# A change to a kernel

A Trainium2 kernel in Tile. Each change is traced through the code before it is run; then its result is given, and at the end why.

## The reference

~~~python
import numpy as np
import jax
import jax.numpy as jnp
def _softmax(x, axis=-1):
    return jax.nn.softmax(x, axis=axis)
def _gelu(x):
    return jax.nn.gelu(x, approximate=True)
def _silu(x):
    return jax.nn.silu(x)
def _sigmoid(x):
    return jax.nn.sigmoid(x)
def _layernorm(x, axis=-1, eps=1e-05):
    m = jnp.mean(x, axis=axis, keepdims=True)
    v = jnp.var(x, axis=axis, keepdims=True)
    return (x - m) / jnp.sqrt(v + eps)
def _scatter_add(tgt, idx, src, axis=0):
    return tgt.at[idx].add(src)
def _segment_sum(src, seg, n):
    return jax.ops.segment_sum(src, seg, n)
kernel_name = 'mk_adaln_d1_jaxref_r4_bd6188'
def setup_inputs(seed: int=0):
    np.random.seed(seed)
    _w = jnp.asarray
    def _L0_attn_setup():
        import jax, jax.numpy as jnp
        import numpy as np
        D_MODEL = 256
        N_HEADS = 16
        SEQ_LEN = 512
        BATCH = 4
        D_HEAD = D_MODEL // N_HEADS
        key = jax.random.key(seed)
        ks = jax.random.split(key, 5)
        s = 1.0 / np.sqrt(D_MODEL)
        x = jax.random.normal(ks[0], (BATCH, SEQ_LEN, D_MODEL), dtype=jnp.float32)
        W_qkv = jax.random.uniform(ks[1], (3 * D_MODEL, D_MODEL), jnp.float32, -s, s)
        b_qkv = jax.random.uniform(ks[2], (3 * D_MODEL,), jnp.float32, -s, s)
        W_o = jax.random.uniform(ks[3], (D_MODEL, D_MODEL), jnp.float32, -s, s)
        b_o = jax.random.uniform(ks[4], (D_MODEL,), jnp.float32, -s, s)
        return {'x': x, 'W_qkv': W_qkv, 'b_qkv': b_qkv, 'W_o': W_o, 'b_o': b_o}
    _L0_attn_in = _L0_attn_setup()
    def _L0_ffn_setup():
        import jax, jax.numpy as jnp
        import numpy as np
        D_MODEL, D_FF, N_EXPERTS, TOP_K = (256, 512, 8, 2)
        B, S = (2, 512)
        key = jax.random.key(seed)
        k1, k2, k3, k4 = jax.random.split(key, 4)
        scale = 0.02
        return {'x': jax.random.normal(k1, (B, S, D_MODEL), dtype=jnp.float32), 'gate_w': jax.random.normal(k2, (D_MODEL, N_EXPERTS), dtype=jnp.float32) * scale, 'w1': jax.random.normal(k3, (N_EXPERTS, D_MODEL, D_FF), dtype=jnp.float32) * scale, 'w2': jax.random.normal(k4, (N_EXPERTS, D_FF, D_MODEL), dtype=jnp.float32) * scale}
    _L0_ffn_in = _L0_ffn_setup()
    _L0_c = _w((lambda *s: np.random.randn(*s).astype(np.float32) * 0.05)(4, 256))
    _L0_wmod = _w((lambda *s: np.random.randn(*s).astype(np.float32) * 0.05)(256, 6 * 256) * 256 ** (-0.5))
    _d = {'L0_attn_x': _L0_attn_in['x'], 'L0_attn_W_qkv': _L0_attn_in['W_qkv'], 'L0_attn_b_qkv': _L0_attn_in['b_qkv'], 'L0_attn_W_o': _L0_attn_in['W_o'], 'L0_attn_b_o': _L0_attn_in['b_o'], 'L0_ffn_gate_w': _L0_ffn_in['gate_w'], 'L0_ffn_w1': _L0_ffn_in['w1'], 'L0_ffn_w2': _L0_ffn_in['w2'], 'L0_c': _L0_c, 'L0_wmod': _L0_wmod}
    _x0 = _d['L0_attn_x']
    _d['L0_attn_x'] = jax.random.normal(jax.random.fold_in(jax.random.key(seed), 1), (4, 1024, 256), dtype=_x0.dtype)
    del _x0
    return _d
def reference(L0_attn_x, L0_attn_W_qkv, L0_attn_b_qkv, L0_attn_W_o, L0_attn_b_o, L0_ffn_gate_w, L0_ffn_w1, L0_ffn_w2, L0_c, L0_wmod):
    def _L0_attn_ref(x, W_qkv, b_qkv, W_o, b_o):
        import jax, jax.numpy as jnp
        import numpy as np
        D_MODEL = 256
        N_HEADS = 16
        SEQ_LEN = 512
        BATCH = 4
        D_HEAD = D_MODEL // N_HEADS
        b, t, d = x.shape
        qkv = x @ W_qkv.T + b_qkv
        qkv = qkv.reshape(b, t, 3, N_HEADS, D_HEAD)
        Q, K, V = jnp.moveaxis(qkv, 2, 0)
        Q = Q.transpose(0, 2, 1, 3)
        K = K.transpose(0, 2, 1, 3)
        V = V.transpose(0, 2, 1, 3)
        scores = jnp.einsum('bhqd,bhkd->bhqk', Q, K) / np.sqrt(D_HEAD)
        causal = jnp.triu(jnp.full((t, t), -jnp.inf, dtype=scores.dtype), k=1)
        attn = jax.nn.softmax(scores + causal, axis=-1)
        O = jnp.einsum('bhqk,bhkd->bhqd', attn, V)
        O = O.transpose(0, 2, 1, 3).reshape(b, t, d)
        return O @ W_o.T + b_o
    def _L0_ffn_ref(x, gate_w, w1, w2):
        import jax, jax.numpy as jnp
        import numpy as np
        D_MODEL, D_FF, N_EXPERTS, TOP_K = (256, 512, 8, 2)
        B, S = (2, 512)
        router_logits = jnp.einsum('bsd,de->bse', x, gate_w)
        top_logits, top_idx = jax.lax.top_k(router_logits, TOP_K)
        top_w = jax.nn.softmax(top_logits, axis=-1)
        combine = jnp.sum(jax.nn.one_hot(top_idx, N_EXPERTS, dtype=x.dtype) * top_w[..., None], axis=-2)
        h = jax.nn.silu(jnp.einsum('bsd,edf->ebsf', x, w1))
        y = jnp.einsum('ebsf,efd->ebsd', h, w2)
        out = jnp.einsum('ebsd,bse->bsd', y, combine)
        return out
    x = L0_attn_x
    mod = (_silu(L0_c) @ L0_wmod).reshape(L0_c.shape[0], 6, 1, -1)
    sa, ca, ga, sb, cb, gb = (mod[:, 0], mod[:, 1], mod[:, 2], mod[:, 3], mod[:, 4], mod[:, 5])
    ga = (2 * (ga >= 0) - 1) * jnp.maximum(jnp.abs(ga), 0.25)
    gb = (2 * (gb >= 0) - 1) * jnp.maximum(jnp.abs(gb), 0.25)
    h = _layernorm(x, axis=-1) * (1 + ca) + sa
    x = x + ga * _L0_attn_ref(h, L0_attn_W_qkv, L0_attn_b_qkv, L0_attn_W_o, L0_attn_b_o)
    h = _layernorm(x, axis=-1) * (1 + cb) + sb
    x = x + gb * _L0_ffn_ref(h, L0_ffn_gate_w, L0_ffn_w1, L0_ffn_w2)
    return x
_drawn_inputs = setup_inputs
def setup_inputs(seed=0):
    import zlib
    import numpy as np
    out = dict(_drawn_inputs(seed))
    spreads = {}
    factors = {'L0_attn_W_qkv': 7.467,
     'L0_attn_b_qkv': 8.0,
     'L0_attn_W_o': 5.903,
     'L0_attn_b_o': 21.513,
     'L0_ffn_gate_w': 4.912,
     'L0_ffn_w1': 4.274,
     'L0_ffn_w2': 4.233,
     'L0_c': 3.062,
     'L0_wmod': 3.011}
    for name, (base, spread) in spreads.items():
        noise = np.random.default_rng([zlib.crc32(name.encode()), seed]).standard_normal(out[name].shape)
        drawn = base * np.exp(spread * noise) if base else spread * noise
        out[name] = jnp.asarray(drawn.astype(out[name].dtype))
    for name, factor in factors.items():
        out[name] = (out[name] * factor).astype(out[name].dtype)
    return out
~~~

## The kernel

This version passes the check below. Parts that the changes do not touch are left out, as marked.

~~~python
from collections import deque
from contextlib import ExitStack
import concourse.bass as bass
import concourse.tile as tile
from concourse import mybir
from concourse.masks import make_identity
from concourse._compat import with_exitstack
F32 = mybir.dt.float32
I32 = mybir.dt.int32
AF = mybir.ActivationFunctionType
ALU = mybir.AluOpType
AX = mybir.AxisListType
PSUM = bass.MemoryType.PSUM
DRAM = bass.MemoryType.DRAM
P = 128
D = 256
NDC = D // P
H = 16
DH = D // H
HW = 32
NQD = H * HW // P
E = 8
FF = 512
NFC = FF // P
BLK = 256
RW = D + 2
EPS = 1e-5
MASKED = -3.0e38
SCALE = 1.0 / DH**0.5
def layer_norm_stats(nc, pool, x_b, eps, tag):
    nt = x_b.shape[1]
    mv = pool.tile([P, nt, 2], F32, tag=f"mv{tag}", name=f"mv{tag}")
    for t in range(nt):
        st = pool.tile([P, 6], F32, tag=f"st{tag}", name=f"st{tag}")
        nc.vector.bn_stats(st, x_b[:, t, :])
        nc.vector.bn_aggr(mv[:, t, :], st)
    ve = pool.tile([P, nt], F32, tag=f"ve{tag}", name=f"ve{tag}")
    nc.vector.tensor_scalar(ve, mv[:, :, 1], EPS, None, ALU.add)
    rs = pool.tile([P, nt], F32, tag=f"rs{tag}", name=f"rs{tag}")
    nc.scalar.activation(rs, mv[:, :, 1], AF.Sqrt, bias=eps)
    nc.vector.reciprocal(rs, rs)
    nw = pool.tile([P, nt], F32, tag=f"nw{tag}", name=f"nw{tag}")
    nc.vector.tensor_tensor(nw, rs, rs, ALU.mult)
    nc.vector.tensor_tensor(nw, nw, ve, ALU.mult)
    nc.vector.tensor_scalar(nw, nw, -0.5, 1.5, ALU.mult, ALU.add)
    nc.vector.tensor_tensor(rs, rs, nw, ALU.mult)
    return mv, rs
def normalized(nc, pool, x_b, mv, rs, half, tag):
    xn = pool.tile([P, 4, D], F32, tag=f"xn{tag}", name=f"xn{tag}")
    for i in range(4):
        t = 4 * half + i
        nc.vector.tensor_scalar(
            xn[:, i, :], x_b[:, t, :], mv[:, t, 0:1], rs[:, t : t + 1], ALU.subtract, ALU.mult
        )
    return xn
def transposed(nc, ps, xn, dc, ident, out, scale, bias):
    for i in range(4):
        nc.tensor.transpose(ps[:, i * P : (i + 1) * P], xn[:, i, dc * P : (dc + 1) * P], ident)
    nc.scalar.activation(out, ps, AF.Identity, bias=bias, scale=scale)
@with_exitstack
def adaln_block_kernel(
    ctx: ExitStack,
    tc: tile.TileContext,
    x: bass.AP,
    wq: bass.AP,
    wk: bass.AP,
    wv: bass.AP,
    bq: bass.AP,
    bk: bass.AP,
    bv: bass.AP,
    wo: bass.AP,
    cT: bass.AP,
    wmod: bass.AP,
    gate_w: bass.AP,
    w1: bass.AP,
    w2: bass.AP,
    out: bass.AP,
):
    nc = tc.nc
    B, T, _ = x.shape
    NT = T // P
    NH = T // 512
    NTOK = B * T
    NB = (2 * NTOK - E) // BLK + E
    EARLY = -(-(2 * (NTOK - T) - E * (BLK - 1)) // BLK)
    ROWS = NTOK + BLK
    JUNK = E * ROWS
    const = ctx.enter_context(tc.tile_pool(name="const", bufs=1))
    xpool = ctx.enter_context(tc.tile_pool(name="xpool", bufs=1))
    dram = ctx.enter_context(tc.tile_pool(name="dram", bufs=1, space=DRAM))
    slots = dram.tile([JUNK + BLK, RW], F32, name="slots")
    results = dram.tile([2 * NTOK, D], F32, name="results")
    blank = dram.tile([BLK, RW], F32, name="blank")
    mods = dram.tile([B, 4, D], F32, name="mods")
    def ctile(shape, name, dtype=F32):
        return const.tile(shape, dtype, tag=name, name=name)
    xs = [xpool.tile([P, NT, D], F32, tag=f"x{b}", name=f"x{b}") for b in range(B)]
    x_view = x.rearrange("b (t p) d -> b p t d", p=P)
    out_view = out.rearrange("b (t p) d -> b p t d", p=P)
    for h in range(2):
        nc.sync.dma_start(out=xs[0][:, 4 * h : 4 * h + 4, :], in_=x_view[0, :, 4 * h : 4 * h + 4, :])
    ident = ctile([P, P], "ident")
    make_identity(nc, ident)
    extra = ctile([P, 1], "extra")
    nc.gpsimd.memset(extra, 0.0)
    for j in range(4):
        nc.gpsimd.affine_select(
            out=extra, in_=extra, compare_op=ALU.not_equal, fill=-1.0, base=-HW * j - DH,
            pattern=[[0, 1]], channel_multiplier=1,
        )
    kmask = ctile([P, P], "kmask")
    nc.gpsimd.memset(kmask, 0.0)
    nc.gpsimd.affine_select(
        out=kmask, in_=kmask, compare_op=ALU.is_ge, fill=MASKED, base=0, pattern=[[1, P]],
        channel_multiplier=-1,
    )
    cmask = ctile([P, 512], "cmask")
    nc.gpsimd.memset(cmask, 0.0)
    nc.gpsimd.affine_select(
        out=cmask[:, 512 - P : 512], in_=cmask[:, 512 - P : 512], compare_op=ALU.is_ge, fill=MASKED,
        base=0, pattern=[[-1, P]], channel_multiplier=1,
    )
    lower, upto = ctile([P, E, E], "lower"), ctile([P, E, E], "upto")
    for mask, op in ((lower, ALU.is_gt), (upto, ALU.is_ge)):
        nc.gpsimd.memset(mask, 1.0)
        nc.gpsimd.affine_select(
            out=mask, in_=mask, compare_op=op, fill=0.0, base=0,
            pattern=[[1, E], [-1, E]], channel_multiplier=0,
        )
    before, ones = ctile([P, P], "before"), ctile([P, P], "ones")
    nc.gpsimd.memset(ones, 1.0)
    nc.gpsimd.memset(before, 1.0)
    nc.gpsimd.affine_select(
        out=before, in_=before, compare_op=ALU.is_gt, fill=0.0, base=0,
        pattern=[[1, P]], channel_multiplier=-1,
    )
    def counted(pattern, name, base=0, channel=0):
        shape = [P, *(n for _, n in pattern)]
        i = ctile(shape, name + "_i", I32)
        nc.gpsimd.iota(i, pattern=pattern, base=base, channel_multiplier=channel)
        f = ctile(shape, name)
        nc.gpsimd.tensor_copy(f, i)
        return i, f
    goes = [counted([[T, B], [1, NT]], f"goes{k}", k * NTOK, NT)[0] for k in range(2)]
    ebase = counted([[ROWS, E]], "ebase")[1]
    steps = counted([[BLK, NTOK // BLK]], "steps")[1]
    blocks = counted([[1, NB - EARLY]], "blocks")[1]
    tables = [ctile([P, 2, n], f"table{i}", I32) for i, n in enumerate((EARLY, NB - EARLY))]
    blank_at = ctile([P, E], "blank_at", I32)
    taken = ctile([P, E + 1], "taken")
    cumt = ctile([P, NT + 1, E], "cumt")
    nc.gpsimd.memset(cumt, 0.0)
    eps = ctile([P, 1], "eps")
# ... lines 154 to 159 left out
    with tc.tile_pool(name="setup", bufs=1) as sp, tc.tile_pool(name="setup2", bufs=2) as sp2, tc.tile_pool(
        name="setup_ps", bufs=2, space=PSUM
    ) as sps:
        sc = sp.tile([P, NDC, B], F32, name="sc")
        nc.scalar.dma_start(out=sc, in_=cT.rearrange("(c p) b -> p c b", p=P))
        wm = sp.tile([P, NDC, 6 * D], F32, name="wm")
        nc.scalar.dma_start(out=wm, in_=wmod.rearrange("(c p) n -> p c n", p=P))
        for w, w_s in ((wq, wq_s), (wk, wk_s)):
            padded = sp2.tile([P, NDC, H, HW], F32, name="padded")
            nc.sync.dma_start(out=padded, in_=w.rearrange("(c p) (h w) -> p c h w", p=P, w=HW))
            nc.gpsimd.tensor_copy(w_s.rearrange("p c (h d) -> p c h d", d=DH), padded[:, :, :, 0:DH])
        nc.scalar.activation(sc, sc, AF.Silu)
        ps_m = sps.tile([P, 4, B], F32, name="ps_m")
# ... lines 173 to 178 left out
        nc.vector.tensor_copy(modT, ps_m)
        nc.vector.tensor_scalar(scale1[:, 0:2, :], modT[:, 2:4, :], 1.0, None, ALU.add)
        rest = sp.tile([B, 4, D], F32, name="rest")
        for n in range(2):
            ps_g = sps.tile([B, 512], F32, name="ps_g")
# ... lines 184 to 189 left out
        rows = sp.tile([B, 4, D], F32, name="rows")
        g = rest[:, 0:4:3, :]
        sg = sp.tile([B, 2, D], F32, name="sg")
        nc.gpsimd.tensor_scalar(sg, g, 0.0, 2.0, ALU.is_ge, ALU.mult)
        nc.vector.scalar_tensor_tensor(g, g, -1.0, g, ALU.mult, ALU.max)
        nc.vector.tensor_scalar(g, g, 0.25, None, ALU.max)
        nc.vector.scalar_tensor_tensor(rows[:, 0:2, :], sg, -1.0, g, ALU.add, ALU.mult)
        nc.gpsimd.tensor_scalar(rows[:, 2, :], rest[:, 2, :], 1.0, None, ALU.add)
        nc.gpsimd.tensor_copy(rows[:, 3, :], rest[:, 1, :])
        nc.scalar.dma_start(out=mods, in_=rows)
    with tc.tile_pool(name="fill", bufs=1) as fp:
        fill = fp.tile([P, BLK // P, RW], F32, name="fill")
        nc.gpsimd.memset(fill, 0.0)
        nc.gpsimd.iota(
            fill[:, :, D].bitcast(I32), pattern=[[0, BLK // P]], base=2 * NTOK, channel_multiplier=0
        )
        for rows in (blank, slots[JUNK : JUNK + BLK, :]):
            nc.scalar.dma_start(out=rows.rearrange("(p j) d -> p j d", p=P), in_=fill)
    rp = ctx.enter_context(tc.tile_pool(name="rp", bufs=1))
    route = {}
    def tmp(name, shape, dtype=F32):
        return rp.tile(shape, dtype, tag=name, name=name)
    def apart(inst, group, others, reason):
        for o in others:
            tc.declare_no_dep(inst, group=o, reason=reason)
        tc.add_to_no_dep_group(group, inst)
    def route_pieces(b, misc):
        def begin():
            route["md"] = tmp("md", [P, 2, D])
            for k in range(2):
                nc.sync.dma_start(out=route["md"][:, k, :], in_=mods[b, 2 + k, :].partition_broadcast(P))
            route["hr"] = tmp("hr", [P, NT, RW])
            route["lg"] = tmp("lg", [P, NT, E])
            route["ln"] = layer_norm_stats(nc, rp, xs[b], eps, "b")
        def rows(half):
            def run():
                mv, rs = route["ln"]
                for i in range(4):
                    t = 4 * half + i
                    row = route["hr"][:, t, 0:D]
                    nc.vector.scalar_tensor_tensor(
                        row, xs[b][:, t, :], mv[:, t, 0:1], route["md"][:, 0, :], ALU.subtract, ALU.mult
                    )
                    nc.vector.scalar_tensor_tensor(
                        row, row, rs[:, t : t + 1], route["md"][:, 1, :], ALU.mult, ALU.add
                    )
            return run
        def turned(half, dc):
            def run():
                if dc == 0:
                    route["h2T"] = tmp("h2T", [P, NDC, 512])
                ps = misc()
                for i in range(4):
                    nc.tensor.transpose(
                        ps[:, i * P : (i + 1) * P], route["hr"][:, 4 * half + i, dc * P : (dc + 1) * P], ident
                    )
                nc.scalar.copy(route["h2T"][:, dc, :], ps)
            return run
        def logits(half):
            def run():
                ps = misc()
                for i in range(4):
                    for dc in range(NDC):
                        nc.tensor.matmul(
                            ps[:, i * E : (i + 1) * E], route["h2T"][:, dc, i * P : (i + 1) * P], gw[:, dc, :],
                            start=(dc == 0), stop=(dc == NDC - 1),
                        )
                nc.vector.tensor_copy(
                    route["lg"][:, 4 * half : 4 * half + 4, :],
                    ps[:, 0 : 4 * E].rearrange("p (i e) -> p i e", e=E),
                )
            return run
        def choose():
            lg = route["lg"]
            other = lg.unsqueeze(2).to_broadcast([P, NT, E, E])
            own = lg.unsqueeze(3).to_broadcast([P, NT, E, E])
            gt, eq = tmp("gt", [P, NT, E, E]), tmp("eq", [P, NT, E, E])
            nc.vector.tensor_tensor(gt, other, own, ALU.is_gt)
            nc.vector.tensor_tensor(eq, other, own, ALU.is_equal)
            nc.vector.tensor_tensor(eq, eq, lower.unsqueeze(1).to_broadcast([P, NT, E, E]), ALU.mult)
            nc.vector.tensor_tensor(gt, gt, eq, ALU.add)
            rank = tmp("rank", [P, NT, E])
            nc.vector.tensor_reduce(rank, gt, AX.X, ALU.add)
            sels, tops = [], []
            for k in range(2):
                s = tmp(f"sel{k}", [P, NT, E])
                nc.vector.tensor_scalar(s, rank, float(k), None, ALU.is_equal)
                pr = tmp("pr", [P, NT, E])
                nc.vector.tensor_tensor(pr, s, lg, ALU.mult)
                top = tmp(f"top{k}", [P, NT])
                nc.vector.tensor_reduce(top, pr, AX.X, ALU.add)
# ... lines 281 to 285 left out
            nc.scalar.activation(ex, ex, AF.Exp)
            wa = tmp("wa", [P, NT])
            nc.vector.tensor_scalar(wa, ex, 1.0, None, ALU.add)
            nc.vector.reciprocal(top_w[:, b, 0, :], wa)
            nc.vector.tensor_tensor(top_w[:, b, 1, :], top_w[:, b, 0, :], ex, ALU.mult)
        def place():
            sels = route["sels"]
            both = tmp("both", [P, NT, E])
# ... lines 294 to 298 left out
            ps = misc()[:, 0 : NT * E]
            nc.tensor.matmul(ps, before, both.rearrange("p t e -> p (t e)"), start=True, stop=False)
            nc.tensor.matmul(ps, ones, cumt[:, 0:NT, :].rearrange("p t e -> p (t e)"), start=False, stop=True)
            at = tmp("at", [P, NT, E])
            nc.vector.tensor_tensor(
                at, ps.rearrange("p (t e) -> p t e", e=E), ebase.unsqueeze(1).to_broadcast([P, NT, E]), ALU.add
            )
            slot = tmp("slot", [P, 2, NT])
            for k in range(2):
                nc.vector.tensor_tensor(sels[k], sels[k], at, ALU.mult)
                nc.vector.tensor_reduce(slot[:, k, :], sels[k], AX.X, ALU.add)
            route["slot"] = tmp("sloti", [P, 2, NT], I32)
            nc.vector.tensor_copy(route["slot"], slot)
        def send(k, half):
            hr = route["hr"]
            ts = slice(4 * half, 4 * half + 4)
            nc.gpsimd.tensor_copy(hr[:, ts, D].bitcast(I32), goes[k][:, b, ts])
            nc.gpsimd.tensor_copy(hr[:, ts, D + 1], top_w[:, b, k, ts])
            for t in range(4 * half, 4 * half + 4):
                sent = nc.gpsimd.indirect_dma_start(
                    out=slots, out_offset=bass.IndirectOffsetOnAxis(ap=route["slot"][:, k, t : t + 1], axis=0),
                    in_=hr[:, t, :], in_offset=None,
                ).ins
                reason = "no two tokens have the same slot, and none has a slot of an earlier full block or a blank"
                if b < B - 1:
                    apart(sent, "sent", ("sent",), reason)
                else:
                    apart(sent, "last", ("sent", "last", "early", "blanks"), reason)
        out = [begin]
        for h in range(NH):
            out += [rows(h), turned(h, 0), turned(h, 1), logits(h)]
        return out + [choose, place] + [lambda k=k, h=h: send(k, h) for k in range(2) for h in range(2)]
    def counts(misc):
        ps = misc()[:, 0:E]
        nc.tensor.matmul(ps, ones, cumt[:, NT, :], start=True, stop=True)
        count = tmp("count", [P, E])
        nc.vector.tensor_copy(count, ps)
        return count
    def n_blocks(count, least, name):
        n = NTOK // BLK
        first = tmp("first_n", [P, n])
        nc.vector.tensor_scalar(first, steps, float(least), None, ALU.add)
        more = tmp("more", [P, E, n])
        nc.vector.tensor_tensor(
            more, count.unsqueeze(2).to_broadcast([P, E, n]), first.unsqueeze(1).to_broadcast([P, E, n]), ALU.is_ge
        )
        nb = tmp(name, [P, E])
        nc.vector.tensor_reduce(nb, more, AX.X, ALU.add)
        return nb
    def ends_of(nb):
        ends = tmp("ends", [P, E, E])
        nc.vector.tensor_tensor(ends, nb.unsqueeze(1).to_broadcast([P, E, E]), upto, ALU.mult)
        end = tmp("end", [P, E])
        nc.vector.tensor_reduce(end, ends, AX.X, ALU.add)
        return end
    def fill_table(table, nb, end, skip):
        n = table.shape[2]
        past = tmp("past", [P, n, E])
        nc.vector.tensor_tensor(
            past, blocks[:, 0:n].unsqueeze(2).to_broadcast([P, n, E]),
            end.unsqueeze(1).to_broadcast([P, n, E]), ALU.is_ge,
        )
        expert, first, live = tmp("expert", [P, n]), tmp("first", [P, n]), tmp("live", [P, n])
# ... lines 362 to 364 left out
        nc.vector.tensor_tensor(width, width, nb, ALU.add)
        nc.vector.tensor_tensor(past, past, width.unsqueeze(1).to_broadcast([P, n, E]), ALU.mult)
        nc.vector.tensor_reduce(first, past, AX.X, ALU.add)
        nc.vector.scalar_tensor_tensor(first, blocks[:, 0:n], skip[:, 0:1], first, ALU.add, ALU.subtract)
        nc.vector.tensor_scalar(first, first, float(BLK), None, ALU.mult)
        nc.vector.tensor_scalar(live, expert, float(E), None, ALU.is_lt)
        nc.vector.tensor_tensor(first, first, live, ALU.mult)
# ... lines 372 to 375 left out
    def early_table(misc):
        nb = n_blocks(counts(misc), BLK, "full")
        end = ends_of(nb)
        nc.vector.memset(taken, 0.0)
        fill_table(tables[0], nb, end, taken)
        ahead = tmp("ahead", [P, E])
        nc.vector.tensor_tensor(ahead, end, nb, ALU.subtract)
        nc.vector.tensor_scalar(ahead, ahead, -1.0, float(EARLY), ALU.mult, ALU.add)
        nc.vector.tensor_scalar(ahead, ahead, 0.0, None, ALU.max)
        nc.vector.tensor_tensor(taken[:, 0:E], ahead, nb, ALU.min)
        nc.vector.tensor_copy(taken[:, E : E + 1], taken[:, E - 1 : E])
    def late_table(misc):
        route["count"] = count = counts(misc)
        at = tmp("blanks", [P, E])
        nc.vector.tensor_tensor(at, count, ebase, ALU.add)
        nc.vector.tensor_copy(blank_at, at)
        nb = n_blocks(count, 1, "part")
        nc.vector.tensor_tensor(nb, nb, taken[:, 0:E], ALU.subtract)
        fill_table(tables[1], nb, ends_of(nb), taken)
    def blanks(first):
        for e in (first, first + 1):
            r = nc.values_load(
                blank_at[0:1, e : e + 1], engines=[mybir.EngineType.SP], min_val=e * ROWS,
                max_val=e * ROWS + NTOK, skip_runtime_bounds_check_because="counts are made on the chip",
            )
            filled = nc.sync.dma_start(out=slots[bass.ds(r, BLK), :], in_=blank).ins
            apart(filled, "blanks", ("sent", "last", "early", "blanks"), "blanks lie behind the tokens")
    with ExitStack() as actx:
        def pool(name, bufs, **kw):
            return actx.enter_context(tc.tile_pool(name=name, bufs=bufs, **kw))
# ... lines 406 to 415 left out
        dnp = actx.enter_context(tc.tile_pool(name="dnp", bufs=3, space=DRAM))
        ps_sc = pool("ps_sc", 7, space=PSUM)
        ps_av = pool("ps_av", 1, space=PSUM)
        def atile(shape, name):
            return apool.tile(shape, F32, tag=name, name=name)
        def load(ap_in, shape, name, eng=nc.sync):
            t = atile(shape, name)
            eng.dma_start(out=t, in_=ap_in)
            return t
# ... lines 425 to 450 left out
        zrows = dnp.tile([4, T], F32, tag="zrows", name="zrows")
        nc.sync.dma_start(out=zrows, in_=qTs[0][0:4, :])
        st = {}
        def bank(name):
            return ps_sc.tile([P, 512], F32, tag="sc", name=name)
        def misc():
            return bank("ps_mi")
        def ln_pieces(b):
            def begin():
                st["ln", b] = layer_norm_stats(nc, small, xs[b], eps, "a")
                st["hT", b] = htp.tile([P, NDC, T], F32, tag="hT", name="hT")
            def piece(half, dc):
                def run():
                    if dc == 0:
                        st["xn", b] = normalized(nc, xnp, xs[b], *st["ln", b], half, "a")
                    transposed(
                        nc, misc(), st["xn", b], dc, ident,
                        st["hT", b][:, dc, half * 512 : (half + 1) * 512],
                        scale1[:, dc, b : b + 1], modT[:, dc, b : b + 1],
                    )
                return run
# ... lines 472 to 474 left out
            def piece(t):
                def run():
                    ps = misc()
                    for dc in range(NDC):
                        nc.tensor.matmul(
                            ps[:, 0:D], st["hT", b][:, dc, t * P : (t + 1) * P], wv_s[:, dc, :],
                            start=(dc == 0), stop=(dc == NDC - 1),
                        )
                    nc.vector.tensor_tensor(
                        vaug[b % 2][:, t, :, 0:DH],
                        ps[:, 0:D].rearrange("p (h d) -> p h d", d=DH),
                        bv_s.rearrange("p (h d) -> p h d", d=DH),
                        ALU.add,
                    )
                return run
            return [piece(t) for t in range(NT)]
        def qk_pieces(b, c):
            def piece(which, part):
                def run():
                    if part == 0:
                        st[which, b, c] = qkc.tile([P, T], F32, tag=which, name=which)
                    w = wq_s if which == "qc" else wk_s
                    cols = slice(part * 256, (part + 1) * 256)
                    ps = misc()[:, 0:256]
                    for dc in range(NDC):
                        nc.tensor.matmul(
                            ps, w[:, dc, c * P : (c + 1) * P], st["hT", b][:, dc, cols],
                            start=(dc == 0), stop=(dc == NDC - 1),
                        )
                    bias, scale = (bq_s, SCALE) if which == "qc" else (bk_s, 1.0)
                    nc.scalar.activation(
                        st[which, b, c][:, cols], ps, AF.Identity, bias=bias[:, c : c + 1], scale=scale
                    )
                return run
            return [piece(w, part) for part in range(T // 256) for w in ("qc", "kc")]
        def spread(u):
            def run():
                b, qd = divmod(u, NQD)
                nc.sync.dma_start(out=qTs[u % 3][DH : P : HW, :], in_=zrows)
                for src, dst in ((st["qc", b, qd // 2], qTs[u % 3]), (st["kc", b, qd // 2], kTs[u % 3])):
                    for j in range(4):
                        r = 64 * (qd % 2) + DH * j
                        nc.sync.dma_start(out=dst[HW * j : HW * j + DH, :], in_=src[r : r + DH, :])
            return run
# ... lines 519 to 521 left out
        def m_step(u, i, j):
# ... lines 523 to 532 left out
            if not last:
                if ("mf", u) not in st:
                    st["mf", u] = mxp.tile([P, 4, 4], F32, tag="mf", name="mf")
                nc.vector.tensor_reduce(st["mf", u][:, j, qt - 4 : qt - 3], ps, AX.X, ALU.max)
                return
            if ("mx", u, half) not in st:
                st["mx", u, half] = mxp.tile([P, 4, 4], F32, tag="mx", name="mx")
# ... lines 540 to 544 left out
        def max_rows(u, half):
            def run():
                ps = misc()[0:16, 0:P]
                nc.tensor.transpose(ps, st["mx", u, half].rearrange("p j i -> p (j i)"), ident)
                rows = mxp.tile([16, P], F32, tag="rows", name="rows")
                nc.scalar.copy(rows, ps)
                nc.sync.dma_start(
                    out=qTs[u % 3][DH : P : HW, half * 512 : (half + 1) * 512], in_=rows
                )
            return run
        s_steps = [(qb, kt) for qb in range(NH) for kt in range(4 * qb + 4)]
        def s_step(u, i, j):
# ... lines 557 to 567 left out
            pt = pp.tile([P, 512], F32, tag="pt", name="pt")
            nc.scalar.activation(pt[:, 0:n], ps[:, 0:n], AF.Exp)
            return pt
        def av_step(u, i, pts):
# ... lines 572 to 574 left out
            if kt == 0:
                st["av"] = ps_av.tile([P, 512], F32, tag="av", name="av")
# ... lines 577 to 582 left out
            if kt < 4 * qb + 3:
                return []
            cols = slice(qb * 512, (qb + 1) * 512)
            ot = nrm.tile([P, 512], F32, tag="ot", name="ot")
            nc.scalar.copy(ot, av)
            if ("oc", b, qd // 2) not in st:
                st["oc", b, qd // 2] = ocp.tile([P, T], F32, tag="oc", name="oc")
            oc = st["oc", b, qd // 2]
            at = 64 * (qd % 2)
            sums = nrm.tile([P, 16], F32, tag="sums", name="sums")
            nc.sync.dma_start(out=sums, in_=ot[DH : P : HW, :])
            for j in range(4):
                r = at + DH * j
                nc.sync.dma_start(out=oc[r : r + DH, cols], in_=ot[HW * j : HW * j + DH, :])
            def invert():
                nc.vector.reciprocal(sums, sums)
                inv = dnp.tile([4, 512], F32, tag="inv", name="inv")
                nc.sync.dma_start(out=inv.rearrange("j (c i) -> (j c) i", i=16), in_=sums)
                rec = nrm.tile([P, 512], F32, tag="rec", name="rec")
                nc.sync.dma_start(
                    out=rec[at : at + 64, :], in_=inv.unsqueeze(1).to_broadcast([4, DH, 512])
                )
                st["rec", u, qb] = rec
            def divide():
                rec = st.pop(("rec", u, qb))
                nc.gpsimd.tensor_tensor(
                    oc[at : at + 64, cols], oc[at : at + 64, cols], rec[at : at + 64, :], ALU.mult
                )
            return [invert, divide]
        def gated_wo(b):
            def run():
                ga = wgp.tile([P, D], F32, tag="ga", name="ga")
                nc.sync.dma_start(out=ga, in_=mods[b, 0, :].partition_broadcast(P))
                st["wg", b] = wgp.tile([P, 2, D], F32, tag="wg", name="wg")
                nc.gpsimd.tensor_tensor(
                    st["wg", b], wo_s, ga.unsqueeze(1).to_broadcast([P, 2, D]), ALU.mult
                )
                nc.gpsimd.tensor_tensor(ga, bo_s, ga, ALU.mult)
                for t in range(NT):
                    nc.gpsimd.tensor_tensor(xs[b][:, t, :], xs[b][:, t, :], ga, ALU.add)
            return run
        def wo_pieces(b):
            def piece(t):
                def run():
                    ps = misc()
                    for c in range(2):
                        nc.tensor.matmul(
                            ps[:, 0:D], st["oc", b, c][:, t * P : (t + 1) * P], st["wg", b][:, c, :],
                            start=(c == 0), stop=(c == 1),
                        )
                    nc.vector.tensor_tensor(xs[b][:, t, :], xs[b][:, t, :], ps[:, 0:D], ALU.add)
                return run
            return [piece(t) for t in range(NT)]
        for f in (
            ln_pieces(0) + qk_pieces(0, 0) + [spread(0)] + qk_pieces(0, 1)
            + [spread(1)] + v_pieces(0)
        ):
            f()
        for i in range(len(m_steps)):
            for j in range(4):
                m_step(0, i, j)
        max_rows(0, 0)()
        NU = B * NQD
        todo = deque([max_rows(0, 1)])
        soon = deque()
        sends = deque()
        pending = None
        step = 0
        def finish(av):
            for k, f in enumerate(av_step(*av)):
                soon.append((step + 2 + 2 * k, f))
        for u in range(NU):
            b, qd = divmod(u, NQD)
            if u + 2 < NU:
                spread(u + 2)()
            if qd == 0 and b + 1 < B:
                st["rest"] = ln_pieces(b + 1) + qk_pieces(b + 1, 0), v_pieces(b + 1) + qk_pieces(b + 1, 1)
            if b + 1 < B:
                one, two = st["rest"]
                todo.extend((one[:10], one[10:], two[:10], two[10:])[qd])
            if qd == 1 and b > 0:
                todo.extend(wo_pieces(b - 1))
# ... lines 665 to 668 left out
            for i in range(len(s_steps)):
                pts = []
                for j in range(4):
                    pts.append(s_step(u, i, j))
                    if u + 1 < NU:
                        m_step(u + 1, i, (j + 2) % 4)
                    if j == 1 and pending is not None:
                        finish(pending)
                if u + 1 < NU and m_steps[i] == (4, 0):
                    todo.appendleft(max_rows(u + 1, 0))
                pending = u, i, pts
                while soon and soon[0][0] <= step:
                    soon.popleft()[1]()
                if todo:
                    todo.popleft()()
                if sends:
                    sends.popleft()()
                step += 1
            while len(todo) > 1:
                todo.popleft()()
            if u + 1 < NU:
                todo.appendleft(max_rows(u + 1, 1))
        finish(pending)
        early_table(misc)
        while soon:
            soon.popleft()[1]()
        todo.extend(wo_pieces(B - 1))
        while todo:
            todo.popleft()()
    gp = ctx.enter_context(tc.tile_pool(name="gp", bufs=1))
    gb = gp.tile([P, B, D], F32, name="gb")
    with ExitStack() as ectx:
        def pool(name, bufs, **kw):
            return ectx.enter_context(tc.tile_pool(name=name, bufs=bufs, **kw))
        AHEAD = 3
        wp = pool("wp", 3 + AHEAD)
        xbp = pool("xbp", 4 + AHEAD)
        xtp = pool("xtp", 2)
        hp = pool("hp", 3)
        yp = pool("yp", 4)
        ps_x = pool("ps_x", 2, space=PSUM)
        ps_h = pool("ps_h", 4, space=PSUM)
        ps_y = pool("ps_y", 2, space=PSUM)
        NJ = BLK // P
        st = {}
        def misc():
            return ps_x.tile([P, 512], F32, tag="x", name="ps_r")
        def fetch(i):
            early = i < EARLY
            table, i = (tables[0], i) if early else (tables[1], i - EARLY)
            e, r = (
                nc.values_load(
                    table[0:1, k, i : i + 1], engines=[mybir.EngineType.SP], min_val=0, max_val=m,
                    skip_runtime_bounds_check_because="the table is made on the chip",
                )
                for k, m in ((0, E - 1), (1, JUNK))
            )
            xb = xbp.tile([P, NJ, RW], F32, tag="xb", name="xb")
            got = nc.sync.dma_start(
                out=xb, in_=slots[bass.ds(r, BLK), :].rearrange("(p j) d -> p j d", j=NJ)
            ).ins
            if early:
                apart(got, "early", ("last", "blanks"), "a full block has no later tokens and no blanks")
            wa = wp.tile([P, NDC, FF], F32, tag="wa", name="wa")
            nc.sync.dma_start(out=wa, in_=w1[bass.ds(e, 1)].rearrange("a (c p) f -> p (a c) f", p=P))
            wb = wp.tile([P, NFC, D], F32, tag="wb", name="wb")
            nc.sync.dma_start(out=wb, in_=w2[bass.ds(e, 1)].rearrange("a (c p) d -> p (a c) d", p=P))
            return xb, wa, wb
        def turned(xb):
            ps = ps_x.tile([P, NDC, BLK], F32, tag="x", name="ps_x")
            for dc in range(NDC):
                for j in range(NJ):
                    nc.tensor.transpose(ps[:, dc, j * P : (j + 1) * P], xb[:, j, dc * P : (dc + 1) * P], ident)
            xt = xtp.tile([P, NDC, BLK], F32, tag="xt", name="xt")
            nc.vector.tensor_copy(xt, ps)
            return xt
        def hidden(xt, w):
            hs = hp.tile([P, NFC, BLK], F32, tag="hs", name="hs")
            for f2 in range(NFC // 2):
                ps = ps_h.tile([P, 2, BLK], F32, tag="h", name="ps_h")
                for k in range(2):
                    fc = 2 * f2 + k
                    for dc in range(NDC):
                        nc.tensor.matmul(
                            ps[:, k, :], w[:, dc, fc * P : (fc + 1) * P], xt[:, dc, :],
                            start=(dc == 0), stop=(dc == NDC - 1),
                        )
                nc.scalar.activation(hs[:, 2 * f2 : 2 * f2 + 2, :], ps, AF.Silu)
            return hs
        def answered(xb, hs, w):
            ps = ps_y.tile([P, NJ, D], F32, tag="y", name="ps_y")
            for j in range(NJ):
                for fc in range(NFC):
                    nc.tensor.matmul(
                        ps[:, j, :], hs[:, fc, j * P : (j + 1) * P], w[:, fc, :],
                        start=(fc == 0), stop=(fc == NFC - 1),
                    )
            y = yp.tile([P, NJ, D], F32, tag="y", name="y")
            for j in range(NJ):
                nc.vector.tensor_scalar(y[:, j, :], ps[:, j, :], xb[:, j, D + 1 : D + 2], None, ALU.mult)
                back = nc.gpsimd.indirect_dma_start(
                    out=results, out_offset=bass.IndirectOffsetOnAxis(ap=xb[:, j, D : D + 1].bitcast(I32), axis=0),
                    in_=y[:, j, :], in_offset=None, bounds_check=2 * NTOK - 1, oob_is_err=False,
                ).ins
                tc.declare_no_dep(back, group="back", reason="no two slots have the same place")
                tc.add_to_no_dep_group("back", back)
        sends = deque(route_pieces(B - 1, misc) + [lambda: late_table(misc)])
        sends.extend(lambda e=e: blanks(e) for e in range(0, E, 2))
        fetched = deque(fetch(i) for i in range(AHEAD))
        ready, last = None, None
        for i in range(NB + 2):
            if i == EARLY - AHEAD:
                while sends:
                    sends.popleft()()
            for _ in range(2):
                if sends:
                    sends.popleft()()
            if i + AHEAD < NB:
                fetched.append(fetch(i + AHEAD))
            if i < NB:
                xb, wa, wb = fetched.popleft()
                new = turned(xb), xb, wa, wb
            if 1 <= i <= NB:
                xt, xb1, wa1, wb1 = ready
                hs = hidden(xt, wa1)
            if last is not None:
                answered(*last)
            last = (xb1, hs, wb1) if 1 <= i <= NB else None
            ready = new
        for b in range(B):
            nc.scalar.dma_start(out=gb[:, b, :], in_=mods[b, 1, :].partition_broadcast(P))
    with tc.tile_pool(name="op", bufs=1) as op:
        def results_of(n):
            b, half = divmod(n, 2)
            y = op.tile([P, 2, 4, D], F32, tag=f"yy{n}", name="yy")
            for k in range(2):
                r = k * NTOK + b * T
                (nc.sync, nc.scalar)[k].dma_start(
                    out=y[:, k],
                    in_=results[r : r + T, :].rearrange("(p t) d -> p t d", p=P)[:, 4 * half : 4 * half + 4],
                )
            return y
        ys = [results_of(n) for n in range(2 * B)]
        for n in range(2 * B):
            b, half = divmod(n, 2)
            y = ys[n]
            for i in range(2):
                at = slice(4 * half + 2 * i, 4 * half + 2 * i + 2)
                a, o = y[:, 0, 2 * i : 2 * i + 2], y[:, 1, 2 * i : 2 * i + 2]
                nc.vector.tensor_tensor(a, a, o, ALU.add)
                nc.vector.tensor_tensor(a, a, gb[:, b : b + 1, :].to_broadcast([P, 2, D]), ALU.mult)
                eng = nc.gpsimd if (2 * n + i) % 5 in (1, 3) else nc.vector
                eng.tensor_tensor(a, a, xs[b][:, at, :], ALU.add)
                nc.sync.dma_start(out=out_view[b, :, at, :], in_=a)
def kernel(**inputs):
    import numpy as np
    import concourse.bacc as bacc
    from concourse.bass_utils import run_bass_kernel_spmd
    a = {k[3:]: np.asarray(v) for k, v in inputs.items()}
    def by_head(m):
        padded = np.zeros((H, HW, m.shape[1]), m.dtype)
        padded[:, :DH] = m.reshape(H, DH, -1)
        return padded
    w_qkv, b_qkv = a["attn_W_qkv"], a["attn_b_qkv"][:, None]
    bk = by_head(b_qkv[D : 2 * D])
    bk[:, DH] = 1.0
    wo = by_head(np.ascontiguousarray(a["attn_W_o"].T))
    wo[0, DH] = a["attn_b_o"]
    laid = {
        "x": a["attn_x"],
        "wq": by_head(w_qkv[:D]).reshape(H * HW, D).T,
        "wk": by_head(w_qkv[D : 2 * D]).reshape(H * HW, D).T,
        "wv": w_qkv[2 * D :].T,
        "bq": by_head(b_qkv[:D]).reshape(NQD, P).T,
        "bk": bk.reshape(NQD, P).T,
        "bv": a["attn_b_qkv"][2 * D :],
        "wo": wo.reshape(H * HW, D),
        "cT": a["c"].T,
        "wmod": a["wmod"],
        "gate_w": a["ffn_gate_w"],
        "w1": a["ffn_w1"],
        "w2": a["ffn_w2"],
    }
    nc = bacc.Bacc("TRN2", target_bir_lowering=False, num_devices=1)
    arrays, args = {}, []
    for name, v in laid.items():
        v = np.ascontiguousarray(v)
        arrays[f"in_{name}_dram"] = v
        args.append(
            nc.dram_tensor(f"in_{name}_dram", v.shape, mybir.dt.from_np(v.dtype), kind="ExternalInput").ap()
        )
    args.append(nc.dram_tensor("out_0_dram", laid["x"].shape, F32, kind="ExternalOutput").ap())
    with tile.TileContext(nc) as tc:
        adaln_block_kernel(tc, *args)
    r = run_bass_kernel_spmd(nc, [arrays], core_ids=[0])
    return r.results[0]["out_0_dram"]
~~~

## The check

Each version is built for the chip and then run in the instruction-level simulator with its race detector on. The run must end, and the outputs must be finite and agree with the reference within bounds. A version can fail by a data race, a semaphore race, a deadlock, NaN or inf, wrong values, a read of memory that it has not written, or a refusal by the build. The simulator fills memory that was never written with NaN and refuses most reads of bytes that still belong to an earlier tile. Tile gives a tile its slot at its first write; tiles of one tag take their slots in the order in which the code first writes them, while other ready work may be reordered; a deadlock over slots is found when the kernel is built. The race detector takes semaphore waits and drains, with what follows from them, as order. Queue order serves between TensorE's matmuls and transposes, except in the row-tile case below; on another engine it does not order a compute instruction's write after an earlier compute instruction's read, whatever the distance. It also counts as data races, when nothing orders them, two engines on one PSUM bank and 32-partition quadrant, reads included; two matmuls from different row tiles of one tiling mode into one bank and quadrant; and two Pool instructions in which different Q7 cores both read or both write the same 16 partitions, the cores being counted from each operand's start partition. A wait on an engine's compute instruction covers its earlier compute instructions. Most reads of SBUF or PSUM bytes last written under another tensor's name are refused, padding included.

## Change 1, to the kernel above

~~~diff
--- before.py
+++ after.py
@@ -23,7 +23,7 @@
 FF = 512
 NFC = FF // P
 BLK = 256
-RW = D + 2
+RW = D + 3
 EPS = 1e-5
 MASKED = -3.0e38
 SCALE = 1.0 / DH**0.5
@@ -89,7 +89,6 @@
     xpool = ctx.enter_context(tc.tile_pool(name="xpool", bufs=1))
     dram = ctx.enter_context(tc.tile_pool(name="dram", bufs=1, space=DRAM))
     slots = dram.tile([JUNK + BLK, RW], F32, name="slots")
-    results = dram.tile([2 * NTOK, D], F32, name="results")
     blank = dram.tile([BLK, RW], F32, name="blank")
     mods = dram.tile([B, 4, D], F32, name="mods")
     def ctile(shape, name, dtype=F32):
@@ -97,6 +96,7 @@
     xs = [xpool.tile([P, NT, D], F32, tag=f"x{b}", name=f"x{b}") for b in range(B)]
     x_view = x.rearrange("b (t p) d -> b p t d", p=P)
     out_view = out.rearrange("b (t p) d -> b p t d", p=P)
+    out_rows = out.rearrange("b t d -> (b t) d")
     for h in range(2):
         nc.sync.dma_start(out=xs[0][:, 4 * h : 4 * h + 4, :], in_=x_view[0, :, 4 * h : 4 * h + 4, :])
     ident = ctile([P, P], "ident")
@@ -141,7 +141,8 @@
         f = ctile(shape, name)
         nc.gpsimd.tensor_copy(f, i)
         return i, f
-    goes = [counted([[T, B], [1, NT]], f"goes{k}", k * NTOK, NT)[0] for k in range(2)]
+    token = counted([[T, B], [P, NT]], "token", 0, 1)[0]
+    batch = counted([[1, B], [0, NT]], "batch")[0]
     ebase = counted([[ROWS, E]], "ebase")[1]
     steps = counted([[BLK, NTOK // BLK]], "steps")[1]
     blocks = counted([[1, NB - EARLY]], "blocks")[1]
@@ -201,7 +202,7 @@
         fill = fp.tile([P, BLK // P, RW], F32, name="fill")
         nc.gpsimd.memset(fill, 0.0)
         nc.gpsimd.iota(
-            fill[:, :, D].bitcast(I32), pattern=[[0, BLK // P]], base=2 * NTOK, channel_multiplier=0
+            fill[:, :, D].bitcast(I32), pattern=[[0, BLK // P]], base=NTOK, channel_multiplier=0
         )
         for rows in (blank, slots[JUNK : JUNK + BLK, :]):
             nc.scalar.dma_start(out=rows.rearrange("(p j) d -> p j d", p=P), in_=fill)
@@ -312,7 +313,9 @@
         def send(k, half):
             hr = route["hr"]
             ts = slice(4 * half, 4 * half + 4)
-            nc.gpsimd.tensor_copy(hr[:, ts, D].bitcast(I32), goes[k][:, b, ts])
+            if k == 0:
+                nc.gpsimd.tensor_copy(hr[:, ts, D].bitcast(I32), token[:, b, ts])
+                nc.gpsimd.tensor_copy(hr[:, ts, D + 2].bitcast(I32), batch[:, b, ts])
             nc.gpsimd.tensor_copy(hr[:, ts, D + 1], top_w[:, b, k, ts])
             for t in range(4 * half, 4 * half + 4):
                 sent = nc.gpsimd.indirect_dma_start(
@@ -631,6 +634,10 @@
                             start=(c == 0), stop=(c == 1),
                         )
                     nc.vector.tensor_tensor(xs[b][:, t, :], xs[b][:, t, :], ps[:, 0:D], ALU.add)
+                    if t % 4 == 3:
+                        at = slice(t - 3, t + 1)
+                        begun = nc.sync.dma_start(out=out_view[b, :, at, :], in_=xs[b][:, at, :]).ins
+                        apart(begun, "begun", ("begun",), "each token is written once")
                 return run
             return [piece(t) for t in range(NT)]
         for f in (
@@ -695,8 +702,6 @@
         todo.extend(wo_pieces(B - 1))
         while todo:
             todo.popleft()()
-    gp = ctx.enter_context(tc.tile_pool(name="gp", bufs=1))
-    gb = gp.tile([P, B, D], F32, name="gb")
     with ExitStack() as ectx:
         def pool(name, bufs, **kw):
             return ectx.enter_context(tc.tile_pool(name=name, bufs=bufs, **kw))
@@ -706,6 +711,7 @@
         xtp = pool("xtp", 2)
         hp = pool("hp", 3)
         yp = pool("yp", 4)
+        gp = pool("gp", 4 + AHEAD)
         ps_x = pool("ps_x", 2, space=PSUM)
         ps_h = pool("ps_h", 4, space=PSUM)
         ps_y = pool("ps_y", 2, space=PSUM)
@@ -733,7 +739,13 @@
             nc.sync.dma_start(out=wa, in_=w1[bass.ds(e, 1)].rearrange("a (c p) f -> p (a c) f", p=P))
             wb = wp.tile([P, NFC, D], F32, tag="wb", name="wb")
             nc.sync.dma_start(out=wb, in_=w2[bass.ds(e, 1)].rearrange("a (c p) d -> p (a c) d", p=P))
-            return xb, wa, wb
+            gs = gp.tile([P, NJ, D], F32, tag="gs", name="gs")
+            for j in range(NJ):
+                nc.gpsimd.indirect_dma_start(
+                    out=gs[:, j, :], out_offset=None, in_=mods.rearrange("b i d -> (b i) d"),
+                    in_offset=bass.IndirectOffsetOnAxis(ap=xb[:, j, D + 2 : D + 3].bitcast(I32), axis=0),
+                )
+            return xb, wa, wb, gs
         def turned(xb):
             ps = ps_x.tile([P, NDC, BLK], F32, tag="x", name="ps_x")
             for dc in range(NDC):
@@ -755,7 +767,7 @@
                         )
                 nc.scalar.activation(hs[:, 2 * f2 : 2 * f2 + 2, :], ps, AF.Silu)
             return hs
-        def answered(xb, hs, w):
+        def answered(xb, hs, w, gs):
             ps = ps_y.tile([P, NJ, D], F32, tag="y", name="ps_y")
             for j in range(NJ):
                 for fc in range(NFC):
@@ -765,13 +777,13 @@
                     )
             y = yp.tile([P, NJ, D], F32, tag="y", name="y")
             for j in range(NJ):
-                nc.vector.tensor_scalar(y[:, j, :], ps[:, j, :], xb[:, j, D + 1 : D + 2], None, ALU.mult)
-                back = nc.gpsimd.indirect_dma_start(
-                    out=results, out_offset=bass.IndirectOffsetOnAxis(ap=xb[:, j, D : D + 1].bitcast(I32), axis=0),
-                    in_=y[:, j, :], in_offset=None, bounds_check=2 * NTOK - 1, oob_is_err=False,
-                ).ins
-                tc.declare_no_dep(back, group="back", reason="no two slots have the same place")
-                tc.add_to_no_dep_group("back", back)
+                nc.vector.scalar_tensor_tensor(
+                    y[:, j, :], ps[:, j, :], xb[:, j, D + 1 : D + 2], gs[:, j, :], ALU.mult, ALU.mult
+                )
+                nc.gpsimd.indirect_dma_start(
+                    out=out_rows, out_offset=bass.IndirectOffsetOnAxis(ap=xb[:, j, D : D + 1].bitcast(I32), axis=0),
+                    in_=y[:, j, :], in_offset=None, bounds_check=NTOK - 1, oob_is_err=False, compute_op=ALU.add,
+                )
         sends = deque(route_pieces(B - 1, misc) + [lambda: late_table(misc)])
         sends.extend(lambda e=e: blanks(e) for e in range(0, E, 2))
         fetched = deque(fetch(i) for i in range(AHEAD))
@@ -786,40 +798,15 @@
             if i + AHEAD < NB:
                 fetched.append(fetch(i + AHEAD))
             if i < NB:
-                xb, wa, wb = fetched.popleft()
-                new = turned(xb), xb, wa, wb
+                xb, wa, wb, gs = fetched.popleft()
+                new = turned(xb), xb, wa, wb, gs
             if 1 <= i <= NB:
-                xt, xb1, wa1, wb1 = ready
+                xt, xb1, wa1, wb1, gs1 = ready
                 hs = hidden(xt, wa1)
             if last is not None:
                 answered(*last)
-            last = (xb1, hs, wb1) if 1 <= i <= NB else None
+            last = (xb1, hs, wb1, gs1) if 1 <= i <= NB else None
             ready = new
-        for b in range(B):
-            nc.scalar.dma_start(out=gb[:, b, :], in_=mods[b, 1, :].partition_broadcast(P))
-    with tc.tile_pool(name="op", bufs=1) as op:
-        def results_of(n):
-            b, half = divmod(n, 2)
-            y = op.tile([P, 2, 4, D], F32, tag=f"yy{n}", name="yy")
-            for k in range(2):
-                r = k * NTOK + b * T
-                (nc.sync, nc.scalar)[k].dma_start(
-                    out=y[:, k],
-                    in_=results[r : r + T, :].rearrange("(p t) d -> p t d", p=P)[:, 4 * half : 4 * half + 4],
-                )
-            return y
-        ys = [results_of(n) for n in range(2 * B)]
-        for n in range(2 * B):
-            b, half = divmod(n, 2)
-            y = ys[n]
-            for i in range(2):
-                at = slice(4 * half + 2 * i, 4 * half + 2 * i + 2)
-                a, o = y[:, 0, 2 * i : 2 * i + 2], y[:, 1, 2 * i : 2 * i + 2]
-                nc.vector.tensor_tensor(a, a, o, ALU.add)
-                nc.vector.tensor_tensor(a, a, gb[:, b : b + 1, :].to_broadcast([P, 2, D]), ALU.mult)
-                eng = nc.gpsimd if (2 * n + i) % 5 in (1, 3) else nc.vector
-                eng.tensor_tensor(a, a, xs[b][:, at, :], ALU.add)
-                nc.sync.dma_start(out=out_view[b, :, at, :], in_=a)
 def kernel(**inputs):
     import numpy as np
     import concourse.bacc as bacc
~~~

### Trace

**Step 1. The diff, in order.**
- `RW` 258 to 259: shapes of `slots`, `blank`, `fill`, `hr`, `xb`.
- DRAM tile `results` goes; `out_rows` is a view of `out`, [4096, 256].
- `goes` becomes `token` (pattern [[1024,4],[128,8]], channel 1) and `batch` (pattern [[1,4],[0,8]], base 0, channel 0).
- `fill` column D now holds NTOK = 4096.
- `send` writes columns D and D+2 for k == 0 only.
- `wo_pieces` stores `xs[b]` to `out_view` after t = 3 and t = 7, group "begun".
- `gb` and the outer `gp` go; a new `gp` has 7 buffers of tag `gs`, [P, 2, 256].
- `fetch` gathers `gs` rows from `mods` by column D+2.
- `answered` multiplies by weight and `gs`, then scatter-adds into `out_rows`; its group "back" goes.
- The loop tuples carry `gs`. The final combine and its stores go.

**Step 2. Row layout.** Column D is the token, D+1 the weight, D+2 the batch. An `xb` partition row is 2*259*4 = 2072 bytes, and every field starts at a multiple of 4. The `(p j) d` views split BLK = 256 rows as 128*2, unaffected by RW. The `fill` memset covers all of 259, so column D+2 of a blank is integer 0. No field is unwritten there.

**Step 3. Token number.** `hr[p, t]` comes from `xs[b][p, t]`, loaded by "b (t p) d", so its token is 1024b + 128t + p. The iota gives exactly that: b = 0, t = 0, p = 5 gives 5; b = 2, t = 3, p = 7 gives 2439; the last is 3072 + 896 + 127 = 4095. `out_rows` is "(b t) d", the same numbering. Correct.

**Step 4. Are columns D and D+2 still valid for k = 1?** `out` lists the sends as (0,0), (0,1), (1,0), (1,1). Both halves are written at k = 0. For k = 1 only column D+1 is rewritten, and token and batch do not depend on k. `hr` is one tile for the batch, and the other writers, `rows(half)`, touch `0:D`. The values persist.

**Step 5. Does the gather wait for its indices?** `xb` is wholly written by `got`, then read by `ap=xb[:, j, D + 2 : D + 3].bitcast(I32)` under the same tile, so Tile has a tracked RAW dependency. `mods` was written by `nc.scalar.dma_start(out=mods, in_=rows)`, all 4*4 rows, and is still the same DRAM tile. The gather reads written bytes. Indices 0 to 3 lie within its 16 rows.

**Step 6. Which row does the index pick?** `mods` is [B, 4, D]; "b i d -> (b i) d" puts (b, i) at row 4b + i. The wanted gate is what the removed line loaded, `mods[b, 1, :]`. This is confirmed by `g = rest[:, 0:4:3, :]` being clamped and written to `rows[:, 0:2, :]`, index 0 being the attention gate (read by `gated_wo` as `mods[b, 0, :]`) and index 1 the FFN gate. The needed rows are 1, 5, 9, 13.
`batch = counted([[1, B], [0, NT]], "batch")[0]` has base 0 and step 1, hence values 0, 1, 2, 3. Can the offset or the view hold the missing 4b + 1? The view starts at row 0 of `mods`, axis 0 is a row of D elements, and no line scales or adds to column D+2: `tensor_copy` copies `batch`, the DMA sends it, `xb` returns it. So:
- b = 0 reads `mods[0, 0]`, the attention gate;
- b = 1 reads `mods[0, 1]`, batch 0's FFN gate;
- b = 2 reads `mods[0, 2]`, which `rows[:, 2, :]` = rest + 1 makes 1 + scale;
- b = 3 reads `mods[0, 3]`, the shift.

**Step 7. Is the size enough to notice?** `L0_c` has spread about 0.15, silu about half of that, and wmod about 0.05*3/16 = 0.009, so a modulation entry is roughly 0.01. Gates are therefore clamped to plus or minus 0.25 by sign. For b = 0 and b = 1 about half the signs are likely to be wrong. For b = 2 the factor is about 1 instead of plus or minus 0.25. For b = 3 it is about 0.01, so the FFN term nearly vanishes. The input setup scales the FFN weights by over 4, so the FFN term is no trifle. All results stay finite.

**Step 8. Accumulation: could two adds overlap?** The DMA page of the Trainium skill warns that an accumulate beside another access to the same bytes loses writes unless the earlier semaphore is awaited. The scatter-adds are in no group, so Tile's WAW tracking on `out` orders each behind the previous. "begun" frees only the initial stores from one another, and they cover distinct slices. The first add depends on the stores. That Tile follows `out`, which is no pool tile, rests on its access history, not on a printed line; a small doubt stays.

**Step 9. Duplicates within one scatter.** The same page says indices must be unique in one DMA. A block holds one expert's slots, and a token has two different experts, so live indices are unique. Blanks carry 4096, above `bounds_check=NTOK - 1`, and are dropped. A block run twice would now add twice; `taken` is subtracted from `nb` in `late_table` and passed as `skip`, which is meant to separate the tables. Some `fill_table` lines are left out, so no more is claimed.

**Step 10. `begun` reads.** The store at t = 3 reads `xs[b][:, 0:4, :]` after four additions, as tracked tile reads; at t = 7 it reads 4 to 7. Later uses of `xs[b]` in `route_pieces` only read. `gated_wo` precedes the product and holds the bias addition. The residual is complete.

**Step 11. Operands.** `scalar_tensor_tensor` reads `ps` (PSUM), a [P,1] SBUF scalar and `gs` (SBUF): one PSUM tensor input, legal on VectorE. Accumulation is issued from `nc.gpsimd`, where the DMA page allows it; neither gather nor scatter casts.

**Step 12. Slots and space.** A `gs` tile lives from `fetch(i+3)` to `answered` two trips after its own: like `xb` it has 7 buffers, enough for 3 ahead plus the current, ready and last blocks. The new expert-phase pool is 7*2048 = 14336 bytes against 4096 removed. The named expert pools total 102624 bytes, `xpool` 32768, leaving over 70 KB for `const` and `rp`. No closed wait is seen.

**Step 13. Forecast.** The certain fault is the gate index: b where 4b + 1 is required, on every schedule, in every batch. The ordering of accumulates on `out` is only a residual doubt. The build and run should end with finite outputs that miss the reference.

Verdict before the run: it gives wrong values (chance of passing: 3 in 100).

### Result

The version gave wrong values.

~~~text
output 0 (4, 1024, 256): relative error 2.094e-01 (under 2e-2 is asked for); farthest at (2, 246, 219): -6.452944755554199 for 2.273282289505005
~~~

## Trying a fix

Step 6 found this fault: `batch` carries b, but row 4b + 1 is wanted. The farthest element, (2, 246, 219), lies in batch 2, whose factor near 1 replaces a gate of magnitude at least 0.25, hence -6.45 for 2.27. The iota must supply 1, 5, 9, 13.

~~~diff
--- before.py
+++ after.py
@@ -143,5 +143,5 @@
         return i, f
     token = counted([[T, B], [P, NT]], "token", 0, 1)[0]
-    batch = counted([[1, B], [0, NT]], "batch")[0]
+    batch = counted([[4, B], [0, NT]], "batch", 1)[0]
     ebase = counted([[ROWS, E]], "ebase")[1]
     steps = counted([[BLK, NTOK // BLK]], "steps")[1]
~~~

Base 1 and step 4 give rows 1, 5, 9 and 13, each batch's FFN gate, all inside the 16 rows of `mods`. Blank rows still carry 0 and their products are dropped by the bounds check. No tile, size or dependency changes. What could remain is a numerical fault hidden by the wrong gates, such as a block added twice; the printed parts of the tables speak against it. Chance of passing: 93 in 100.

The patched version passed the check.

The pass confirms that the index was the only fault the check could see: with base 1 and step 4 the gather picks the right gates, and no block added twice showed. It does not prove the left-out table lines for other inputs, and the patched version was not run on a chip. The patch cures the fault and gives up nothing of the change.

## Why change 1 failed

The rule comes from the code's `[B, 4, D]` layout: flattened by "b i d -> (b i) d", batch b's FFN gate is row 4b + 1. Before the change `mods[b, 1, :]` named both indices and the slice did the arithmetic. All the wrong rows are written and in bounds, so only the comparison objects. A chip would compute the same wrong product.

The trace in hindsight. Step 6 decided it, by setting the iota's 0 to 3 against row 4b + 1. Step 7 then sized the damage, and its factor of about 1 for batch 2 matches where the error is largest. Recounted: 2439 and 4095 in step 3, 14336 and 102624 bytes in step 12, and six live `gs` tiles under 7 buffers all hold. Step 10 leans on left-out lines for where `gated_wo` runs, and step 9 leaves `fill_table` open. The patched version keeps the initial stores, the bounds check and the accumulating scatters, all as the change wrote them, so its pass removes the doubt of step 8 about tracking on `out` as far as the simulator goes; the chip is not settled by it.

To carry over. When a direct slice such as `mods[b, 1, :]` becomes a gather by a computed index, work out the flattened row from the table's full shape and compare it with each value that the index takes.
